# A change to a kernel

A Trainium2 kernel in raw Bass. Each change is traced through the code before it is run; then its result is given, and at the end why.

## The inputs

From the reference program:

~~~python
kernel_name = 'mk_adj_preln_d4_adj_r2_d3ea9e'
~~~

The reference program's inputs, by name, type and shape:

~~~text
x: float32 [8, 1024, 256]
adj: float32 [8, 1024, 1024]
L0_gnn_Wq_w: float32 [256, 256]
L0_gnn_Wq_b: float32 [256]
L0_gnn_Wk_w: float32 [256, 256]
L0_gnn_Wk_b: float32 [256]
L0_gnn_Wv_w: float32 [256, 256]
L0_gnn_Wv_b: float32 [256]
L1_gnn_w: float32 [256, 256]
L2_gnn_W: float32 [256, 512]
L3_gnn_Wv: float32 [256, 256]
L3_gnn_bv: float32 [256]
L3_gnn_aw: float32 [512, 1]
L3_gnn_ab: float32 [1]
L3_gnn_Wk: float32 [3, 256, 256]
L3_gnn_bk: float32 [3, 256]
~~~

## The kernel

This version passes the check below. Parts that the changes do not touch are left out, as marked.

~~~python
from contextlib import ExitStack
import concourse.bass as bass
from concourse import mybir
F32 = mybir.dt.float32
F32R = mybir.dt.float32r
ALU = mybir.AluOpType
ACT = mybir.ActivationFunctionType
P = 128
B, N, D = 8, 1024, 256
NB = N // P
FB = D // P
CH = 512
BPC = CH // P
NT = NB * (N // CH)
NV = NT // 2
RW = D + 2
ACCS = 4
S_BANK = 4
HRING = 3
R3_RING = 3
RING = 3
LN_EPS, DEG_EPS, SUM_EPS = 1e-5, 1e-6, 1e-12
LNS = 4 * NB
RES = 5 * NB
ENDS = {0: BPC, BPC: BPC + 1, BPC + 1: NB}
DEN = NB + len(ENDS)
RDEN = 2 * len(ENDS) + 1
L0, L1, L2, L3A, L3B = (NB * k for k in range(5))
BLOCKS_PE = "O4 T0 O5 T1 J0 O6 T2 J1 T3 J2 O7 T4 J3 T5 J4 F0 T6 J5 F1 T7 J6 F2 J7 F3 F4 F5 F6 F7"
BLOCKS_ACT = "N0 H0 N1 N2 H1 R0 N3 H2 R1 N4 H3 R2 N5 H4 R3 N6 H5 R4 H6 R5 N7 H7 R6 R7"
BLOCKS_DVE = ("X0 S0 X1 S1 X2 S2 H0 X3 S3 H1 X4 S4 R0 H2 R1 X5 S5 H3 X6 S6 R2 H4 R3 X7 S7 H5 R4 H6 R5 "
              "H7 R6 R7 Q0")
WEIGHTS_PE = ("O4 T0 O5 T1 J0 O6 T2 J1 I0 T3 J2 T4 I1 O7 J3 I2 T5 I3 G0 J4 G1 T6 J5 I4 T7 J6 G2 I5 J7 "
              "G3 I6 G4 I7 G5 V0 G6 V1 V2 V3 G7 V4 V5 V6 V7")
WEIGHTS_ACT = ("N0 H0 N1 N2 H1 R0 N3 H2 R1 N4 H3 R2 N5 H4 R3 N6 C0 N7 H5 G0 R4 H6 E0 H7 G1 R5 R6 E1 W0 "
               "G2 R7 E2 C1 W1 G3 E3 G4 W2 E4 G5 W3 E5 W4 E6 G6 W5 E7 W6 G7 W7 K0 K1 K2 K3")
WEIGHTS_DVE = ("X0 S0 X1 S1 X2 S2 H0 X3 S3 H1 X4 S4 R0 H2 R1 X5 S5 H3 X6 S6 R2 H4 X7 S7 R3 L0 H5 R4 H6 "
               "L1 H7 P0 R5 R6 L2 P1 R7 W0 L3 P2 W1 L4 P3 W2 L5 P4 W3 L6 P5 W4 L7 D0 Y0 Y1 Y2 Y3 P6 W5 "
               "P7 W6 W7")
WEIGHTS_POOL = "N0 N1 N2 N3 N4 N5 N6 N7 S0 S1 S2 S3 S4 K4 K5 K6 K7 S5 S6 S7 B0 B1"
TAIL_PE = "E0 E1 T4 E2 T5 E3 J4 T6 J5 T7 F4 J6 F5 J7 F6 F7"
TAIL_ACT = "N4 N5 H4 N6 H5 N7 R4 H6 R5 H7 R6 R7"
TAIL_DVE = "X4 S4 X5 X6 S5 X7 S6 S7 H4 H5 R4 H6 R5 H7 R6 R7"
FIRST_ACT = "N0 N1 N2 H0 H1 N3 H2 N4 H3 N5 H4 N6 H5 N7 H6 H7"
LAST_PE = "T0 T1 E0 E1 E2 T2 E3 T3 F4 T4 F5 T5 F6 T6 F7 T7 O4 t0 t1 O5 t2 O6 t3 O7"
LAST_ACT = "N0 N1 N2 H0 H1 K4 K5 K6 K7 N3 H2 N4 H3 N5 H4 N6 H5 N7 H6 H7 t0 t1 t2 t3"
LAST_DVE = ("S0 S1 S2 K0 K1 K2 K3 S3 S4 D4 Y4 D5 Y5 H0 Y6 Y7 H1 S5 H2 S6 H3 S7 H4 H5 H6 X0 H7 X1 X2 "
            "X3 X4 t0 t1 X5 t2 X6 t3 X7")
def gnn_program(nc, x_d, adjT_d, Wq_d, Wk_d, bq_d, bk_d, WvT_d, bv_d, w1_d, w2_d,
                wv3T_d, bv3_d, aw_d, ab_d, wk2_d, wk10_d, bk3_d, out_d):
    ctx = ExitStack()
    with ctx:
        def sb(name, shape, dt=F32):
            return ctx.enter_context(nc.sbuf_tensor(name, shape, dt))
        def sem(name):
            return ctx.enter_context(nc.semaphore(name))
        KB = 1024
        base = -(-nc.sbuf_base // 32) * 32
        sb("slab", [P, 108 * KB // 4])
        def at(name, shape, dt, off):
            return nc.alloc_sbuf_tensor_at(name, shape, dt, offset=base + off)
        a_hi = at("a_hi", [P, NB, N], F32R, 0)
        a_lo = at("a_lo", [P, NB, N], F32R, 32 * KB)
        a_work = at("a_work", [P, NB, N], F32, 32 * KB)
        t_hi = at("t_hi", [P, FB, N], F32R, 64 * KB)
        t_lo = at("t_lo", [P, FB, N], F32R, 72 * KB)
# ... lines 67 to 75 left out
        wq_raw = at("wq_raw", [P, FB, D], F32, 0)
        wk_raw = at("wk_raw", [P, FB, D], F32, 2 * KB)
        wv_raw = at("wv_raw", [P, FB, D], F32, 32 * KB)
        w1_raw = at("w1_raw", [P, FB, D], F32, 34 * KB)
        wv3_raw = at("wv3_raw", [P, FB, D], F32, 8 * KB)
        wk2_raw = at("wk2_raw", [P, FB, D], F32, 36 * KB)
        w2_raw = at("w2_raw", [P, FB, 2 * D], F32, 38 * KB)
        wk10_raw = at("wk10_raw", [P, FB, 2 * D], F32, 42 * KB)
        bk3_raw = at("bk3_raw", [P, 3, D], F32, 46 * KB)
        bq_raw = at("bq_raw", [P, FB], F32, 23 * KB)
        bk_raw = at("bk_raw", [P, FB], F32, 23 * KB + 32)
        bv3_raw = at("bv3_raw", [P, FB], F32, 23 * KB + 64)
        aw_raw = at("aw_raw", [P, 2, FB], F32, 23 * KB + 96)
        ab_raw = at("ab_raw", [P, 1], F32, 23 * KB + 128)
        bb = at("bb", [P, 2, FB], F32, 23 * KB + 160)
        aws = at("aws", [P, FB], F32, 23 * KB + 192)
        ones = at("ones", [P, P], F32, 24 * KB)
        sums = at("sums", [P, 2], F32, 25 * KB)
        bk_two = at("bk_two", [P, D], F32, 49 * KB)
        x_in = sb("x_in", [P, NB, D])
        x = sb("x", [P, NB, D])
        r_hi = [sb(f"r{k}_hi", [P, NB, RW], F32R) for k in range(2)]
        r_lo = [sb(f"r{k}_lo", [P, NB, D], F32R) for k in range(2)]
        adj_in = sb("adj_in", [P, 2, 2, CH])
        wm = [sb(f"wm_{s}", [P, FB, D], F32R) for s in ("hi", "lo")]
        wv = [sb(f"wv_{s}", [P, FB, RW], F32R) for s in ("hi", "lo")]
        w1 = [sb(f"w1_{s}", [P, FB, D], F32R) for s in ("hi", "lo")]
        w2 = [sb(f"w2_{s}", [P, FB, 2 * D], F32R) for s in ("hi", "lo")]
        wk2 = [sb(f"wk2_{s}", [P, FB, RW], F32R) for s in ("hi", "lo")]
        wk10 = [sb(f"wk10_{s}", [P, FB, 2 * D], F32R) for s in ("hi", "lo")]
        bv_row = sb("bv_row", [P, D])
# ... lines 107 to 111 left out
        mv = sb("mv", [P, NB, 2])
        ve = sb("ve", [P, NB])
        rstd = sb("rstd", [P, NB])
        nmr = sb("nmr", [P, NB])
        minus_half = sb("minus_half", [P, 1])
        tc = sb("tc", [P, FB])
        g0 = sb("g0", [P, 1])
        s0 = sb("s0", [P, 1])
# ... lines 120 to 123 left out
        esi = sb("esi", [P, NB])
        rden = sb("rden", [P, NB])
        ps = ctx.enter_context(nc.psum_tensor("ps", [P, 8, CH], F32))
        w_loaded, w_more_loaded = sem("w_loaded"), sem("w_more_loaded")
        x_loaded, stored = sem("x_loaded"), sem("stored")
        adj_loaded = [sem("adj_loaded0"), sem("adj_loaded1")]
        setup_v, setup_p, setup_a, setup_pe = sem("setup_v"), sem("setup_p"), sem("setup_a"), sem("setup_pe")
        bn_done, mv_done = sem("bn_done"), sem("mv_done")
        ve_done, rstd_done, nmr_done = sem("ve_done"), sem("rstd_done"), sem("nmr_done")
        xb_done = sem("xb_done")
        h_done, hthi_done = sem("h_done"), sem("hthi_done")
        tr_done = sem("tr_done")
        htlo_done = sem("htlo_done")
# ... lines 137 to 147 left out
        gh_done, g1_done, own_done = sem("gh_done"), sem("g1_done"), sem("own_done")
        ghi_done, glo_done, glo_late_done = sem("ghi_done"), sem("glo_done"), sem("glo_late_done")
        SETUP_BB = 2 + 2 + 1 + 3
        SETUP_T = SETUP_BB + (2 + 1 + 2) * FB
        SETUP_V = SETUP_T + 2 * FB + 4
        SETUP_P = 3 + 5 + 2
        WEIGHTS = ((wv, wv_raw), (w1, w1_raw), (w2, w2_raw), (wk2, wk2_raw), (wk10, wk10_raw))
        R_OF = {L0: 0, L1: 1, L2: 0, L3A: 1, L3B: 0}
        N_W, N_W_MORE = 8, 7
        def tr_bank(l, j):
            return 7 if j % 2 == 0 or (l == 1 and j < BPC) else 5
        def pj_bank(l, j):
            if l == 0:
                return (6, 7)[j % 2]
            return 6 if j % 2 == 0 or (l == 1 and j < BPC) else 4
        def last_use(bank, l, j):
            q = l * NB + j
            return next((p + 1 for p in range(q - 1, -1, -1) if bank(*divmod(p, NB)) == bank(l, j)), 0)
        T_BANKS = (7, 5, 7, 5)
        SI_BANKS = (0, 1)
        GH_BANKS = (2, 3, 7, 6, 5, 4, 7, 6)
        NEXT = 4
        def term(which, j):
            return terms[:, which + j // BPC, j % BPC]
        def bank_of(k):
            return slice(k.start % ACCS, k.start % ACCS + k.stop - k.start)
        def blk(j):
            return slice(j * P, (j + 1) * P)
        def pair(v):
            c, m = v // (NB // 2), v % (NB // 2) * 2
            return slice(m, m + 2), chunk(c)
        def chunk(c):
            return slice(c * CH, (c + 1) * CH)
        block = ctx.enter_context(nc.Block())
        @block.sync
        def _(sp):
            def halves(w):
                return w.rearrange("(a p) n -> p a n", p=P)
            def load_x(i):
                sp.dma_start(x_in[:], x_d[i].rearrange("(j p) d -> p j d", p=P)).then_inc(x_loaded, 16)
            def load_adj(i, s):
                c, pair_of = s % 8 // 4, s % 4
                src = adjT_d[i].rearrange("(a m p) n -> a p m n", m=2, p=P)[pair_of][:, :, chunk(c)]
                sp.dma_start(adj_in[:, s % 2], src).then_inc(adj_loaded[s % 2], 16)
            def freed(i, s):
                if s <= 9:
                    sp.wait_ge(mul_done, i * NT + 2 * (s - 1))
                    sp.wait_ge(alo_done, i * NV + s - 1)
                else:
                    sp.wait_ge(mul3_done, i * NV + s - 9)
            def graph(i, more):
                for s in range(2, 8):
                    freed(i, s)
                    load_adj(i, s)
                sp.wait_ge(res_read, i * RES + L1)
                if more:
                    load_x(i + 1)
                for s in range(8, 16):
                    freed(i, s)
                    load_adj(i, s)
                if more:
                    for s in range(16, 18):
                        freed(i, s)
                        load_adj(i + 1, s - 16)
                for j, end in ((0, 4), (4, 8)) if more else ((0, 4), (4, 6), (6, 7), (7, 8)):
                    store(i, j, end)
            def store(i, j, end):
                sp.wait_ge(out_done, i * NB + end)
                sp.dma_start(out_d[i].rearrange("(j p) d -> p j d", p=P)[:, j:end],
                             x[:, j:end]).then_inc(stored, 16)
            for dst, src in (
                (wk_raw[:], halves(Wk_d)), (wq_raw[:], halves(Wq_d)), (bq_raw[:], bq_d), (bk_raw[:], bk_d),
                (wv3_raw[:], halves(wv3T_d)), (bv3_raw[:], bv3_d), (aw_raw[:], aw_d),
                (ab_raw[:], ab_d.partition_broadcast(P)),
            ):
                sp.dma_start(dst, src).then_inc(w_loaded, 16)
            load_x(0)
            for k, (dst, src) in enumerate((
                (wv_raw[:], halves(WvT_d)), (bv_row[:], bv_d.partition_broadcast(P)),
                (w1_raw[:], halves(w1_d)), (w2_raw[:], halves(w2_d)), (wk2_raw[:], halves(wk2_d)),
                (wk10_raw[:], halves(wk10_d)), (bk3_raw[:], bk3_d.partition_broadcast(P)),
            )):
                sp.dma_start(dst, src).then_inc(w_more_loaded, 16)
                if k == 1:
                    for s in range(2):
                        load_adj(0, s)
            for i in range(B):
                graph(i, i + 1 < B)
            sp.wait_ge(stored, 16 * (1 + 2 * (B - 1) + 4))
        @block.gpsimd
        def _(pool):
            gp = nc.gpsimd
            gp.memset(ident[:], 0.0).then_inc(setup_p, 1)
            gp.memset(minus_half[:], -0.5).then_inc(setup_p, 1)
            pool.wait_ge(setup_p, 2)
            gp.affine_select(out=ident[:], in_=ident[:], compare_op=ALU.not_equal, fill=1.0, base=0,
                             pattern=[[-1, P]], channel_multiplier=1).then_inc(setup_p, 1)
            def rstds(i, l, j):
                q = l * NB + j + 1
                pool.wait_ge(mv_done, i * LNS + q)
                gp.tensor_scalar(ve[:, j:j + 1], mv[:, j, 1:2], LN_EPS, 1.0, ALU.add, ALU.mult).then_inc(ve_done, 1)
                pool.wait_ge(ve_done, i * LNS + q)
                gp.tensor_tensor(rstd[:, j:j + 1], ve[:, j:j + 1], minus_half[:], ALU.pow).then_inc(rstd_done, 1)
                pool.wait_ge(rstd_done, i * LNS + q)
                gp.tensor_scalar(nmr[:, j:j + 1], mv[:, j, 0:1], rstd[:, j:j + 1], -1.0,
                                 ALU.mult, ALU.mult).then_inc(nmr_done, 1)
            def own3(i, c):
                pool.wait_ge(g1_done, i * NB + (c + 1) * BPC)
                gp.tensor_tensor(terms[:, OWN + c], terms[:, OWN + c],
                                 bk_row[:].unsqueeze(1).broadcast_to([P, BPC, D]), ALU.add).then_inc(own_done, 1)
            def split_g(i, j):
                pool.wait_ge(ghi_done, i * NB + j + 1)
                gp.tensor_tensor(r_lo[0][:, j, 0:D], term(G1, j), r_hi[0][:, j, 0:D].bitcast(F32),
                                 ALU.subtract).then_inc(glo_late_done, 1)
            for j in range(NB):
                rstds(0, 0, j)
            steps = [3]
            def link(ins):
                steps[0] += 1
                ins.then_inc(setup_p, 1)
                pool.wait_ge(setup_p, steps[0])
            pool.wait_ge(w_more_loaded, 16 * N_W_MORE)
            for k, ((hi, lo), raw) in enumerate(WEIGHTS):
                width = raw.shape[2]
                pool.wait_ge(setup_a, k + 1)
                link(gp.tensor_tensor(lo[:, :, 0:width], raw[:], hi[:, :, 0:width].bitcast(F32), ALU.subtract))
            link(gp.tensor_tensor(bk_two[:], bk3_raw[:, 0], bk3_raw[:, 1], ALU.add))
            link(gp.tensor_tensor(bk_row[:], bk_two[:], bk3_raw[:, 2], ALU.add))
            assert steps[0] == SETUP_P
            for i in range(B):
                for v in range(NV):
                    for j in range(2 * v, min(2 * v + 2, NB)):
                        pool.wait_ge(h_done, i * LNS + j + 1)
                        gp.tensor_tensor(x_in[:, j], x_in[:, j], bv_row[:], ALU.add).then_inc(xb_done, 1)
                    for j in {4: (0, 1, 2), 5: (3,)}.get(v, ()):
                        rstds(i, 1, j)
                for j in range(BPC, NB):
                    rstds(i, 1, j)
                for j in range(NB):
                    rstds(i, 2, j)
                for what, j in WEIGHTS_POOL.split():
                    if what == "S":
                        if i + 1 < B:
                            rstds(i, NEXT, int(j))
                    else:
                        {"N": lambda i, j: rstds(i, 3, j), "B": own3, "K": split_g}[what](i, int(j))
        @block.scalar
        def _(act):
            sc = nc.scalar
            def norm(i, l, j):
                q = l * NB + j + 1
                act.wait_ge(nmr_done, i * LNS + q)
                if q > HRING:
                    act.wait_ge(tr_done, i * LNS + q - HRING)
                src = x_in if l in (0, NEXT) else x
                sc.activation(h[:, (q - 1) % HRING], src[:, j], ACT.Relu, bias=nmr[:, j:j + 1],
                              scale=rstd[:, j:j + 1]).then_inc(h_done, 1)
            def ht(i, l, j):
                act.wait_ge(tr_done, i * LNS + l * NB + j + 1)
                sc.copy(ht_hi[:, :, blk(j)],
                        ps[:, tr_bank(l, j), 0:D].rearrange("p (a n) -> p a n", a=FB)).then_inc(hthi_done, 1)
            def right(i, l, j):
                k = l % 2
                act.wait_ge(pj_done, i * LNS + l * NB + j + 1)
                if l == 2:
                    sc.copy(term(OWN, j), ps[:, pj_bank(l, j), D:2 * D])
                if l == 3:
                    if j >= R3_RING:
                        act.wait_ge(rlo_done, i * LNS + l * NB + j - R3_RING + 1)
                        act.wait_ge(sj_done, i * NB + j - R3_RING + 1)
                        act.wait_ge(si_done, i * NB + j - R3_RING + 1)
                    sc.copy(r3[:, j % R3_RING], ps[:, pj_bank(l, j), 0:D + 2]).then_inc(r3_done, 1)
                    sc.activation(esi[:, j:j + 1], ps[:, pj_bank(l, j), D + 1:D + 2], ACT.Exp,
                                  scale=-0.2).then_inc(esi_done, 1)
                sc.copy(r_hi[k][:, j, 0:D], ps[:, pj_bank(l, j), 0:D]).then_inc(rhi_done, 1)
            def adj_hi(i, v):
                mb, n = pair(v)
                act.wait_ge(adj_loaded[v % 2], i * 128 + 16 * (v // 2 + 1))
                sc.copy(a_hi[:, mb, n], adj_in[:, v % 2]).then_inc(ahi_done, 1)
            def t_split(i, l, v):
                db, c = v // 2, v % 2
                act.wait_ge(tp_done, i * 4 + l + v + 1)
                sc.activation(t_hi[:, db, chunk(c)], ps[:, T_BANKS[v]], ACT.Identity,
                              bias=tc[:, db:db + 1]).then_inc(thi_done, 1)
            def weighed(i, t):
                c, m = divmod(t, NB)
                if m == NB - 1:
                    act.wait_ge(res_done, i * RES + (c + 1) * BPC)
                else:
                    act.wait_ge(pv_done, i * (NT - 2) + t - c + 1)
            def expo(i, t):
                m = t % NB
# ... lines 340 to 346 left out
            def p_split(i, t):
                act.wait_ge(mul_done, i * NT + t + 1)
                sc.copy(p_hi[:, t % RING], p_work[:, t % RING]).then_inc(phi_done, 1)
            def si_copy(i, c):
                act.wait_ge(si_done, i * NB + (c + 1) * BPC)
                sc.mul(si8[:, chunk(c)], ps[:, SI_BANKS[c]], 0.8).then_inc(si_read, 1)
# ... lines 353 to 367 left out
            def g_split(i, j):
                act.wait_ge(res_read, i * RES + L3A + j + 1)
                sc.copy(r_hi[0][:, j, 0:D], term(G1, j)).then_inc(ghi_done, 1)
            AFTER = {9: [(norm, 0)], 10: [(norm, 1), (norm, 2)], 11: [(ht, 0)],
# ... lines 372 to 376 left out
                     "K": lambda i, l, j: g_split(i, j), "t": t_split}
            for what, j in FIRST_ACT.split():
                steps[what](0, 0, int(j))
            act.wait_ge(w_more_loaded, 16 * N_W_MORE)
            for (hi, lo), raw in WEIGHTS:
                sc.copy(hi[:, :, 0:raw.shape[2]], raw[:]).then_inc(setup_a, 1)
            act.wait_ge(setup_v, SETUP_T)
            for v in range(4):
                t_split(0, 0, v)
            act.wait_ge(setup_v, SETUP_V)
            for i in range(B):
                right(i, 0, 0)
# ... lines 389 to 410 left out
        def _(dve):
            ve_ = nc.vector
            steps = [0]
            def link(ins):
                steps[0] += 1
                ins.then_inc(setup_v, 1)
                dve.wait_ge(setup_v, steps[0])
            def split(w, dst, src):
                link(ve_.tensor_copy(dst(w[0]), src))
                link(ve_.tensor_tensor(dst(w[1]), src, dst(w[0]).bitcast(F32), ALU.subtract))
# ... lines 421 to 425 left out
            link(ve_.memset(ones[:], 1.0))
            def stats(i, l, j):
                q = l * NB + j + 1
                if l in (0, NEXT):
                    if j == 0:
                        dve.wait_ge(x_loaded, i * 16 + (16 if l == 0 else 32))
                elif l == 3:
                    dve.wait_ge(x2_done, i * NB + j + 1)
                else:
                    dve.wait_ge(res_read, i * RES + (l - 1) * NB + j + 1)
                src = x_in if l in (0, NEXT) else x
                ve_.bn_stats(bn[:, j], src[:, j]).then_inc(bn_done, 1)
                dve.wait_ge(bn_done, i * LNS + q)
                ve_.bn_aggr(mv[:, j], bn[:, j]).then_inc(mv_done, 1)
            def ht(i, l, j):
                dve.wait_ge(hthi_done, i * LNS + l * NB + j + 1)
                ve_.tensor_tensor(ht_lo[:, :, blk(j)], ps[:, tr_bank(l, j), 0:D].rearrange("p (a n) -> p a n", a=FB),
                                  ht_hi[:, :, blk(j)].bitcast(F32), ALU.subtract).then_inc(htlo_done, 1)
            def right(i, l, j):
                k = l % 2
                dve.wait_ge(rhi_done, i * LNS + l * NB + j + 1)
                last = ps[:, pj_bank(l, j), D:D + 1]
                if l == 0:
                    ve_.tensor_scalar(g[:, j:j + 1], last, g0[:], None, ALU.add)
                ve_.tensor_tensor(r_lo[k][:, j, 0:D], ps[:, pj_bank(l, j), 0:D],
                                  r_hi[k][:, j, 0:D].bitcast(F32), ALU.subtract).then_inc(rlo_done, 1)
# ... lines 452 to 459 left out
            def res0(i, j):
# ... lines 461 to 465 left out
                    dve.wait_ge(rden_done, i * RDEN + n + 1)
                if j == 0:
                    dve.wait_ge(stored, i * 32 + 16)
                dve.wait_ge(xb_done, i * NB + j + 1)
                ve_.scalar_tensor_tensor(out=x[:, j], in0=ps[:, j % ACCS, 0:D], scalar=rden[:, j:j + 1],
                                         in1=x_in[:, j], op0=ALU.mult, op1=ALU.add).then_inc(res_read, 1)
            def res1(i, j):
                dve.wait_ge(res_done, i * RES + L1 + j + 1)
                ve_.tensor_scalar(den[:, j:j + 1], ps[:, j % ACCS, D:D + 1], DEG_EPS, None,
                                  ALU.max).then_inc(den_done, 1)
                ve_.tensor_tensor(x[:, j], ps[:, j % ACCS, 0:D], x[:, j], ALU.add).then_inc(res_read, 1)
            def divide2(i, _):
                dve.wait_ge(den_done, i * DEN + NB)
                ve_.reciprocal(rden[:], den[:]).then_inc(rden_done, 1)
# ... lines 480 to 512 left out
            def adj_loads(i, s):
                dve.wait_ge(adj_loaded[s % 2], i * 128 + 16 * (s // 2 + 1))
# ... lines 515 to 525 left out
            def split_adj(i, v):
                mb, n = pair(v)
                if (i, v) == (0, 0):
                    dve.wait_ge(setup_p, SETUP_P)
                dve.wait_ge(ahi_done, i * NV + v + 1)
                ve_.tensor_tensor(a_lo[:, mb, n], adj_in[:, v % 2], a_hi[:, mb, n].bitcast(F32),
                                  ALU.subtract).then_inc(alo_done, 1)
# ... lines 533 to 550 left out
            AFTER = {8: [(stats, 0)], 9: [(stats, 1), (stats, 2)], 10: [(stats, 3)], 11: [(ht, 0)],
                     12: [(ht, 1), (right, 0)], 13: [(ht, 2), (right, 1)], 14: [(ht, 3), (right, 2)],
                     15: [(right, 3)]}
            def t_split(i, l, v):
                db, c = v // 2, v % 2
                dve.wait_ge(thi_done, i * 4 + l + v + 1)
                ve_.scalar_tensor_tensor(out=t_lo[:, db, chunk(c)], in0=ps[:, T_BANKS[v]],
                                         scalar=tc[:, db:db + 1], in1=t_hi[:, db, chunk(c)].bitcast(F32),
                                         op0=ALU.add, op1=ALU.subtract).then_inc(tlo_done, 1)
            dve.wait_ge(w_loaded, 16 * N_W)
            link(ve_.tensor_tensor(bb[:, 0], bq_raw[:], bk_raw[:], ALU.mult))
            link(ve_.tensor_tensor(aws[:], aw_raw[:, 0], aw_raw[:, 1], ALU.add))
            link(ve_.tensor_tensor(bb[:, 1], bv3_raw[:], aws[:], ALU.mult))
            assert steps[0] == SETUP_BB
            for j in range(NB):
                stats(0, 0, j)
            dve.wait_ge(setup_pe, 1)
            for fb in range(FB):
                split(wm, lambda w: w[:, fb], ps[:, fb, 0:D])
                link(ve_.tensor_copy(tc[:, fb:fb + 1], ps[:, 2 + fb, 1:2]))
                ht(0, 0, 2 * fb)
                ht(0, 0, 2 * fb + 1)
            for fb in range(FB):
                split(wv, lambda w: w[:, fb, D:D + 1], ps[:, 2 + fb, 0:1])
            assert steps[0] == SETUP_T
            for j in range(4, NB):
                ht(0, 0, j)
            t_split(0, 0, 0)
            for fb in range(FB):
                split(wk2, lambda w: w[:, fb, D:D + 2], ps[:, 2 + fb, 2:4])
            t_split(0, 0, 1)
            link(ve_.tensor_copy(sums[:, 0:1], ps[:, 4, 0:1]))
            link(ve_.tensor_copy(sums[:, 1:2], ps[:, 4, 1:2]))
            link(ve_.tensor_copy(g0[:], sums[:, 0:1]))
            link(ve_.tensor_tensor(s0[:], sums[:, 1:2], ab_raw[:], ALU.add))
            assert steps[0] == SETUP_V
            t_split(0, 0, 2)
            t_split(0, 0, 3)
            ve_.memset(u[:, 0, 0:1], 0.0).then_inc(stored, 16)
            for i in range(B):
                right(i, 0, 0)
# ... lines 592 to 617 left out
        @block.tensor
        def _(pe):
            mm = nc.tensor.matmul
            pe.wait_ge(w_loaded, 16 * N_W)
            pe.wait_ge(setup_v, SETUP_BB)
            for fb in range(FB):
                for ob in range(FB):
                    mm(ps[:, fb, 0:D], wk_raw[:, ob, blk(fb)], wq_raw[:, ob], start=ob == 0, stop=ob == 1)
                for w, vec, col in ((wk_raw, bq_raw[:].unsqueeze(1), 0), (wq_raw, bk_raw[:].unsqueeze(1), 1),
                                    (wv3_raw, aw_raw[:], 2)):
                    for ob in range(FB):
                        mm(ps[:, 2 + fb, col:col + vec.shape[1]], w[:, ob, blk(fb)], vec[:, :, ob],
                           start=ob == 0 and col == 0, stop=ob == 1, skip_group_check=True)
            pe.wait_ge(setup_p, 3)
            for ob in range(FB):
                last = mm(ps[:, 4, 0:2], ones[:], bb[:, :, ob], start=ob == 0, stop=ob == 1)
            last.then_inc(setup_pe, 1)
            def three(out, a_hi_, a_lo_, b_hi, b_lo, first, last):
                mm(out, a_hi_, b_hi, start=first, stop=False)
                mm(out[:, 0:b_lo.shape[-1]], a_hi_, b_lo, start=False, stop=False)
                return mm(out, a_lo_, b_hi, start=False, stop=last)
            def tr(i, l, j):
                q = l * NB + j
                pe.wait_ge(h_done, i * LNS + q + 1)
                if last_use(tr_bank, l, j):
                    pe.wait_ge(htlo_done, i * LNS + last_use(tr_bank, l, j))
                for fb in range(FB):
                    last = nc.tensor.transpose(ps[:, tr_bank(l, j), blk(fb)], h[:, q % HRING, blk(fb)], ident[:])
                last.then_inc(tr_done, 1)
            def pj(i, l, j):
                q = l * NB + j
                w = (wv, w1, w2, wk2)[l]
                width = w[0].shape[2]
                pe.wait_ge(htlo_done, i * LNS + q + 1)
                if (l, j) == (0, 1):
                    pe.wait_ge(tlo_done, i * 4 + 3)
                if l == 3 and j >= 2:
                    pe.wait_ge(rhi_done, i * LNS + last_use(pj_bank, l, j))
                elif last_use(pj_bank, l, j):
                    pe.wait_ge(rlo_done, i * LNS + last_use(pj_bank, l, j))
                if l == 1 and j == 0:
                    pe.wait_ge(setup_v, SETUP_V)
                    pe.wait_ge(setup_p, SETUP_P)
                for fb in range(FB):
                    last = three(ps[:, pj_bank(l, j), 0:width], ht_hi[:, fb, blk(j)], ht_lo[:, fb, blk(j)],
                                 w[0][:, fb], w[1][:, fb], fb == 0, fb == FB - 1)
                last.then_inc(pj_done, 1)
            def agg(i, a, m, j, wait=None):
                k = R_OF[a]
                n = a + j
                if m == 0 and n >= ACCS and n - L3A not in range(ACCS):
                    pe.wait_ge(res_read, i * RES + n - ACCS + 1)
                width = D if a in (L2, L3B) else RW
                last = three(ps[:, j % ACCS, 0:width], a_hi[:, m, blk(j)], a_lo[:, m, blk(j)],
                             r_hi[k][:, m, 0:width], r_lo[k][:, m, 0:D], m == 0, m == NB - 1)
                if m == NB - 1:
                    last.then_inc(res_done, 1)
# ... lines 675 to 681 left out
            def single(i, a, j):
                for m in range(NB):
                    agg(i, a, m, j)
# ... lines 685 to 733 left out
            def early(i, a, j):
                if j == 0:
                    if a == L3B:
                        pe.wait_ge(glo_done, i * BPC + BPC)
                    else:
                        pe.wait_ge(rlo_done, i * LNS + a + BPC)
                        pe.wait_ge(alo_done, i * NV + NV)
                for m in range(BPC):
                    agg(i, a, m, j)
            def t_product(i, l, v):
                db, c = v // 2, v % 2
                pe.wait_ge(htlo_done, i * LNS + l * NB + NB)
                if v >= 2:
                    pe.wait_ge(tlo_done, i * 4 + l + v - 1)
                for fb in range(FB):
                    last = three(ps[:, T_BANKS[v]], wm[0][:, fb, blk(db)], wm[1][:, fb, blk(db)],
                                 ht_hi[:, fb, chunk(c)], ht_lo[:, fb, chunk(c)], fb == 0, fb == FB - 1)
                last.then_inc(tp_done, 1)
            def si_row(i, j):
                c = j // BPC
                pe.wait_ge(r3_done, i * NB + j + 1)
                if j % BPC == 0:
                    pe.wait_ge(res_read, i * RES + L2 + BPC + SI_BANKS[c] + 1)
                nc.tensor.transpose(ps[:, SI_BANKS[c], blk(j % BPC)],
                                    r3[:, j % R3_RING, D + 1:D + 2].broadcast_to([P, P]),
                                    ident[:]).then_inc(si_done, 1)
# ... lines 760 to 772 left out
            def weighed(i, v):
                c = v // (NB // 2)
                if v == 0:
                    pe.wait_ge(g1_done, i * NB + 2)
                    pe.wait_ge(si_read, i * 2 + 2)
                pe.wait_ge(rlo_done, i * LNS + 3 * NB + min(2 * v + 2, NB))
                pe.wait_ge(wlo_done, i * NV + v + 1)
                for m in range(2 * v % NB, 2 * v % NB + 2):
                    for j in range(c * BPC, (c + 1) * BPC):
                        agg(i, L3A, m, j)
            AFTER = {10: [(tr, 0)], 11: [(tr, 1), (pj, 0)], 12: [(tr, 2), (pj, 1)],
                     13: [(tr, 3), (pj, 2)], 14: [(pj, 3)]}
            for j in range(NB):
                tr(0, 0, j)
            pe.wait_ge(setup_v, SETUP_T)
            for v in range(4):
                t_product(0, 0, v)
            pe.wait_ge(setup_p, 3 + 1)
            for i in range(B):
                pj(i, 0, 0)
                pj(i, 0, 1)
# ... lines 794 to 811 left out
def kernel(x, adj, L0_gnn_Wq_w, L0_gnn_Wq_b, L0_gnn_Wk_w, L0_gnn_Wk_b, L0_gnn_Wv_w, L0_gnn_Wv_b,
# ... lines 813 to 816 left out
    def col(v):
        return np.asarray(v).reshape(-1, P).T
    def row(v):
        return np.asarray(v).reshape(1, -1)
# ... lines 821 to 836 left out
    args = [nc.dram_tensor(n, a.shape, mybir.dt.from_np(a.dtype), kind="ExternalInput").ap()
            for n, a in arrays.items()]
    out = nc.dram_tensor("out_dram", (B, N, D), F32, kind="ExternalOutput").ap()
# ... lines 840 to 843 left out
~~~

## The check

Each version is built for the chip and then run in the instruction-level simulator with its race detector on. The run must end, and the outputs must be finite and agree with the reference within bounds. A version can fail by a data race, a semaphore race, a deadlock, NaN or inf, wrong values, a read of memory that it has not written, or a refusal by the build. The simulator fills memory that was never written with NaN and refuses most reads of bytes that still belong to an earlier tile. The race detector takes semaphore waits and drains, with what follows from them, as order. Queue order serves between TensorE's matmuls and transposes, except in the row-tile case below; on another engine it does not order a compute instruction's write after an earlier compute instruction's read, whatever the distance. It also counts as data races, when nothing orders them, two engines on one PSUM bank and 32-partition quadrant, reads included; two matmuls from different row tiles of one tiling mode into one bank and quadrant; and two Pool instructions in which different Q7 cores both read or both write the same 16 partitions, the cores being counted from each operand's start partition. A wait on an engine's compute instruction covers its earlier compute instructions. Most reads of SBUF or PSUM bytes last written under another tensor's name are refused, padding included.

## Change 1, to the kernel above

~~~diff
--- before.py
+++ after.py
@@ -41,7 +41,9 @@
 TAIL_PE = "E0 E1 T4 E2 T5 E3 J4 T6 J5 T7 F4 J6 F5 J7 F6 F7"
 TAIL_ACT = "N4 N5 H4 N6 H5 N7 R4 H6 R5 H7 R6 R7"
 TAIL_DVE = "X4 S4 X5 X6 S5 X7 S6 S7 H4 H5 R4 H6 R5 H7 R6 R7"
-FIRST_ACT = "N0 N1 N2 H0 H1 N3 H2 N4 H3 N5 H4 N6 H5 N7 H6 H7"
+FIRST_PE = "M0 M1 T0 T1 a0 T2 b0 T3 c0 T4 a1 T5 b1 t0 t1 T6 c1 T7 o0 t2 t3"
+FIRST_ACT = "N0 N1 N2 H0 H1 N3 H2 N4 H3 N5 H4 N6 H5 N7 t0 H6 t1 H7 t2 t3"
+FIRST_DVE = "S0 S1 S2 S3 S4 S5 S6 S7 B0 H0 H1 M0 H2 M1 H3 H4 H5 C0 t0 H6 t1 H7 V0 t2 t3"
 LAST_PE = "T0 T1 E0 E1 E2 T2 E3 T3 F4 T4 F5 T5 F6 T6 F7 T7 O4 t0 t1 O5 t2 O6 t3 O7"
 LAST_ACT = "N0 N1 N2 H0 H1 K4 K5 K6 K7 N3 H2 N4 H3 N5 H4 N6 H5 N7 H6 H7 t0 t1 t2 t3"
 LAST_DVE = ("S0 S1 S2 K0 K1 K2 K3 S3 S4 D4 Y4 D5 Y5 H0 Y6 Y7 H1 S5 H2 S6 H3 S7 H4 H5 H6 X0 H7 X1 X2 "
@@ -56,7 +58,7 @@
             return ctx.enter_context(nc.semaphore(name))
         KB = 1024
         base = -(-nc.sbuf_base // 32) * 32
-        sb("slab", [P, 108 * KB // 4])
+        sb("slab", [P, 124 * KB // 4])
         def at(name, shape, dt, off):
             return nc.alloc_sbuf_tensor_at(name, shape, dt, offset=base + off)
         a_hi = at("a_hi", [P, NB, N], F32R, 0)
@@ -76,12 +78,12 @@
         wq_raw = at("wq_raw", [P, FB, D], F32, 0)
         wk_raw = at("wk_raw", [P, FB, D], F32, 2 * KB)
         wv_raw = at("wv_raw", [P, FB, D], F32, 32 * KB)
-        w1_raw = at("w1_raw", [P, FB, D], F32, 34 * KB)
+        w1_raw = at("w1_raw", [P, FB, D], F32, 108 * KB)
         wv3_raw = at("wv3_raw", [P, FB, D], F32, 8 * KB)
-        wk2_raw = at("wk2_raw", [P, FB, D], F32, 36 * KB)
-        w2_raw = at("w2_raw", [P, FB, 2 * D], F32, 38 * KB)
-        wk10_raw = at("wk10_raw", [P, FB, 2 * D], F32, 42 * KB)
-        bk3_raw = at("bk3_raw", [P, 3, D], F32, 46 * KB)
+        wk2_raw = at("wk2_raw", [P, FB, D], F32, 110 * KB)
+        w2_raw = at("w2_raw", [P, FB, 2 * D], F32, 112 * KB)
+        wk10_raw = at("wk10_raw", [P, FB, 2 * D], F32, 116 * KB)
+        bk3_raw = at("bk3_raw", [P, 3, D], F32, 120 * KB)
         bq_raw = at("bq_raw", [P, FB], F32, 23 * KB)
         bk_raw = at("bk_raw", [P, FB], F32, 23 * KB + 32)
         bv3_raw = at("bv3_raw", [P, FB], F32, 23 * KB + 64)
@@ -90,12 +92,11 @@
         bb = at("bb", [P, 2, FB], F32, 23 * KB + 160)
         aws = at("aws", [P, FB], F32, 23 * KB + 192)
         ones = at("ones", [P, P], F32, 24 * KB)
-        sums = at("sums", [P, 2], F32, 25 * KB)
-        bk_two = at("bk_two", [P, D], F32, 49 * KB)
+        bk_two = at("bk_two", [P, D], F32, 123 * KB)
         x_in = sb("x_in", [P, NB, D])
-        x = sb("x", [P, NB, D])
+        x = at("x", [P, NB, D], F32, 108 * KB)
         r_hi = [sb(f"r{k}_hi", [P, NB, RW], F32R) for k in range(2)]
-        r_lo = [sb(f"r{k}_lo", [P, NB, D], F32R) for k in range(2)]
+        r_lo = [sb("r0_lo", [P, NB, D], F32R), at("r1_lo", [P, NB, D], F32R, 116 * KB)]
         adj_in = sb("adj_in", [P, 2, 2, CH])
         wm = [sb(f"wm_{s}", [P, FB, D], F32R) for s in ("hi", "lo")]
         wv = [sb(f"wv_{s}", [P, FB, RW], F32R) for s in ("hi", "lo")]
@@ -113,6 +114,7 @@
         ve = sb("ve", [P, NB])
         rstd = sb("rstd", [P, NB])
         nmr = sb("nmr", [P, NB])
+        neg = sb("neg", [P, NB])
         minus_half = sb("minus_half", [P, 1])
         tc = sb("tc", [P, FB])
         g0 = sb("g0", [P, 1])
@@ -124,10 +126,13 @@
         esi = sb("esi", [P, NB])
         rden = sb("rden", [P, NB])
         ps = ctx.enter_context(nc.psum_tensor("ps", [P, 8, CH], F32))
-        w_loaded, w_more_loaded = sem("w_loaded"), sem("w_more_loaded")
+        qk_loaded, w_loaded, wv_loaded, bv_loaded, w_more_loaded = (
+            sem("qk_loaded"), sem("w_loaded"), sem("wv_loaded"), sem("bv_loaded"), sem("w_more_loaded"))
+        x_first = [sem(f"x_first{k}") for k in range(4)]
+        neg_done = sem("neg_done")
         x_loaded, stored = sem("x_loaded"), sem("stored")
         adj_loaded = [sem("adj_loaded0"), sem("adj_loaded1")]
-        setup_v, setup_p, setup_a, setup_pe = sem("setup_v"), sem("setup_p"), sem("setup_a"), sem("setup_pe")
+        setup_v, setup_p, setup_pe = sem("setup_v"), sem("setup_p"), sem("setup_pe")
         bn_done, mv_done = sem("bn_done"), sem("mv_done")
         ve_done, rstd_done, nmr_done = sem("ve_done"), sem("rstd_done"), sem("nmr_done")
         xb_done = sem("xb_done")
@@ -148,12 +153,14 @@
         gh_done, g1_done, own_done = sem("gh_done"), sem("g1_done"), sem("own_done")
         ghi_done, glo_done, glo_late_done = sem("ghi_done"), sem("glo_done"), sem("glo_late_done")
         SETUP_BB = 2 + 2 + 1 + 3
-        SETUP_T = SETUP_BB + (2 + 1 + 2) * FB
-        SETUP_V = SETUP_T + 2 * FB + 4
-        SETUP_P = 3 + 5 + 2
+        SETUP_M = SETUP_BB + 2 * FB
+        SETUP_T = SETUP_M + 1 + 2
+        SETUP_V = SETUP_T + 2 + 2
+        SETUP_WV = 3 + 2
+        SETUP_P = SETUP_WV + 2 * 4 + 2
         WEIGHTS = ((wv, wv_raw), (w1, w1_raw), (w2, w2_raw), (wk2, wk2_raw), (wk10, wk10_raw))
         R_OF = {L0: 0, L1: 1, L2: 0, L3A: 1, L3B: 0}
-        N_W, N_W_MORE = 8, 7
+        N_QK, N_W, N_W_MORE = 2, 6, 5
         def tr_bank(l, j):
             return 7 if j % 2 == 0 or (l == 1 and j < BPC) else 5
         def pj_bank(l, j):
@@ -164,6 +171,7 @@
             q = l * NB + j
             return next((p + 1 for p in range(q - 1, -1, -1) if bank(*divmod(p, NB)) == bank(l, j)), 0)
         T_BANKS = (7, 5, 7, 5)
+        T_FIRST = (0, 1, 0, 1)
         SI_BANKS = (0, 1)
         GH_BANKS = (2, 3, 7, 6, 5, 4, 7, 6)
         NEXT = 4
@@ -178,11 +186,11 @@
             return slice(m, m + 2), chunk(c)
         def chunk(c):
             return slice(c * CH, (c + 1) * CH)
+        def halves(w):
+            return w.rearrange("(a p) n -> p a n", p=P)
         block = ctx.enter_context(nc.Block())
         @block.sync
         def _(sp):
-            def halves(w):
-                return w.rearrange("(a p) n -> p a n", p=P)
             def load_x(i):
                 sp.dma_start(x_in[:], x_d[i].rearrange("(j p) d -> p j d", p=P)).then_inc(x_loaded, 16)
             def load_adj(i, s):
@@ -215,22 +223,16 @@
                 sp.wait_ge(out_done, i * NB + end)
                 sp.dma_start(out_d[i].rearrange("(j p) d -> p j d", p=P)[:, j:end],
                              x[:, j:end]).then_inc(stored, 16)
+            for k in range(4):
+                sp.dma_start(x_in[:, 2 * k:2 * k + 2],
+                             x_d[0].rearrange("(j p) d -> p j d", p=P)[:, 2 * k:2 * k + 2]).then_inc(x_first[k], 16)
+            for s in range(2):
+                load_adj(0, s)
             for dst, src in (
-                (wk_raw[:], halves(Wk_d)), (wq_raw[:], halves(Wq_d)), (bq_raw[:], bq_d), (bk_raw[:], bk_d),
-                (wv3_raw[:], halves(wv3T_d)), (bv3_raw[:], bv3_d), (aw_raw[:], aw_d),
-                (ab_raw[:], ab_d.partition_broadcast(P)),
-            ):
-                sp.dma_start(dst, src).then_inc(w_loaded, 16)
-            load_x(0)
-            for k, (dst, src) in enumerate((
-                (wv_raw[:], halves(WvT_d)), (bv_row[:], bv_d.partition_broadcast(P)),
                 (w1_raw[:], halves(w1_d)), (w2_raw[:], halves(w2_d)), (wk2_raw[:], halves(wk2_d)),
                 (wk10_raw[:], halves(wk10_d)), (bk3_raw[:], bk3_d.partition_broadcast(P)),
-            )):
+            ):
                 sp.dma_start(dst, src).then_inc(w_more_loaded, 16)
-                if k == 1:
-                    for s in range(2):
-                        load_adj(0, s)
             for i in range(B):
                 graph(i, i + 1 < B)
             sp.wait_ge(stored, 16 * (1 + 2 * (B - 1) + 4))
@@ -259,21 +261,40 @@
                 pool.wait_ge(ghi_done, i * NB + j + 1)
                 gp.tensor_tensor(r_lo[0][:, j, 0:D], term(G1, j), r_hi[0][:, j, 0:D].bitcast(F32),
                                  ALU.subtract).then_inc(glo_late_done, 1)
-            for j in range(NB):
-                rstds(0, 0, j)
+            def rstds_first(k):
+                n = slice(k.start, k.stop)
+                count = k.stop - k.start
+                pool.wait_ge(mv_done, k.stop)
+                gp.tensor_scalar(ve[:, n], mv[:, n, 1], LN_EPS, 1.0, ALU.add, ALU.mult).then_inc(ve_done, count)
+                gp.tensor_scalar(neg[:, n], mv[:, n, 0], -1.0, 1.0, ALU.mult, ALU.mult).then_inc(neg_done, count)
+                pool.wait_ge(ve_done, k.stop)
+                gp.tensor_tensor(rstd[:, n], ve[:, n], minus_half[:].broadcast_to([P, count]),
+                                 ALU.pow).then_inc(rstd_done, count)
+                pool.wait_ge(neg_done, k.stop)
+                pool.wait_ge(rstd_done, k.stop)
+                gp.tensor_tensor(nmr[:, n], neg[:, n], rstd[:, n], ALU.mult).then_inc(nmr_done, count)
+            rstds_first(range(0, 2))
+            rstds_first(range(2, 4))
+            rstds_first(range(4, 8))
             steps = [3]
             def link(ins):
                 steps[0] += 1
                 ins.then_inc(setup_p, 1)
                 pool.wait_ge(setup_p, steps[0])
-            pool.wait_ge(w_more_loaded, 16 * N_W_MORE)
             for k, ((hi, lo), raw) in enumerate(WEIGHTS):
                 width = raw.shape[2]
-                pool.wait_ge(setup_a, k + 1)
+                if k == 0:
+                    pool.wait_ge(wv_loaded, 16)
+                elif k == 1:
+                    pool.wait_ge(w_more_loaded, 16 * N_W_MORE)
+                link(gp.tensor_copy(hi[:, :, 0:width], raw[:]))
                 link(gp.tensor_tensor(lo[:, :, 0:width], raw[:], hi[:, :, 0:width].bitcast(F32), ALU.subtract))
+                if k == 0:
+                    assert steps[0] == SETUP_WV
             link(gp.tensor_tensor(bk_two[:], bk3_raw[:, 0], bk3_raw[:, 1], ALU.add))
             link(gp.tensor_tensor(bk_row[:], bk_two[:], bk3_raw[:, 2], ALU.add))
             assert steps[0] == SETUP_P
+            pool.wait_ge(bv_loaded, 16)
             for i in range(B):
                 for v in range(NV):
                     for j in range(2 * v, min(2 * v + 2, NB)):
@@ -294,6 +315,14 @@
         @block.scalar
         def _(act):
             sc = nc.scalar
+            for dst, src, loaded in (
+                (wk_raw[:], halves(Wk_d), qk_loaded), (wq_raw[:], halves(Wq_d), qk_loaded),
+                (wv_raw[:], halves(WvT_d), wv_loaded), (bq_raw[:], bq_d, w_loaded), (bk_raw[:], bk_d, w_loaded),
+                (wv3_raw[:], halves(wv3T_d), w_loaded), (bv3_raw[:], bv3_d, w_loaded), (aw_raw[:], aw_d, w_loaded),
+                (ab_raw[:], ab_d.partition_broadcast(P), w_loaded),
+                (bv_row[:], bv_d.partition_broadcast(P), bv_loaded),
+            ):
+                act.dma_start(dst, src).then_inc(loaded, 16)
             def norm(i, l, j):
                 q = l * NB + j + 1
                 act.wait_ge(nmr_done, i * LNS + q)
@@ -325,9 +354,12 @@
                 act.wait_ge(adj_loaded[v % 2], i * 128 + 16 * (v // 2 + 1))
                 sc.copy(a_hi[:, mb, n], adj_in[:, v % 2]).then_inc(ahi_done, 1)
             def t_split(i, l, v):
-                db, c = v // 2, v % 2
+                db, c = v % 2, v // 2
+                if (i, l, v) == (0, 0, 0):
+                    act.wait_ge(setup_v, SETUP_T)
                 act.wait_ge(tp_done, i * 4 + l + v + 1)
-                sc.activation(t_hi[:, db, chunk(c)], ps[:, T_BANKS[v]], ACT.Identity,
+                bank = (T_FIRST if (i, l) == (0, 0) else T_BANKS)[v]
+                sc.activation(t_hi[:, db, chunk(c)], ps[:, bank], ACT.Identity,
                               bias=tc[:, db:db + 1]).then_inc(thi_done, 1)
             def weighed(i, t):
                 c, m = divmod(t, NB)
@@ -377,12 +409,6 @@
                      "K": lambda i, l, j: g_split(i, j), "t": t_split}
             for what, j in FIRST_ACT.split():
                 steps[what](0, 0, int(j))
-            act.wait_ge(w_more_loaded, 16 * N_W_MORE)
-            for (hi, lo), raw in WEIGHTS:
-                sc.copy(hi[:, :, 0:raw.shape[2]], raw[:]).then_inc(setup_a, 1)
-            act.wait_ge(setup_v, SETUP_T)
-            for v in range(4):
-                t_split(0, 0, v)
             act.wait_ge(setup_v, SETUP_V)
             for i in range(B):
                 right(i, 0, 0)
@@ -426,9 +452,11 @@
             link(ve_.memset(ones[:], 1.0))
             def stats(i, l, j):
                 q = l * NB + j + 1
-                if l in (0, NEXT):
+                if l == 0:
+                    dve.wait_ge(x_first[j // 2], 16)
+                elif l == NEXT:
                     if j == 0:
-                        dve.wait_ge(x_loaded, i * 16 + (16 if l == 0 else 32))
+                        dve.wait_ge(x_loaded, i * 16 + 16)
                 elif l == 3:
                     dve.wait_ge(x2_done, i * NB + j + 1)
                 else:
@@ -466,6 +494,7 @@
                     dve.wait_ge(rden_done, i * RDEN + n + 1)
                 if j == 0:
                     dve.wait_ge(stored, i * 32 + 16)
+                    dve.wait_ge(setup_p, SETUP_P)
                 dve.wait_ge(xb_done, i * NB + j + 1)
                 ve_.scalar_tensor_tensor(out=x[:, j], in0=ps[:, j % ACCS, 0:D], scalar=rden[:, j:j + 1],
                                          in1=x_in[:, j], op0=ALU.mult, op1=ALU.add).then_inc(res_read, 1)
@@ -526,7 +555,7 @@
             def split_adj(i, v):
                 mb, n = pair(v)
                 if (i, v) == (0, 0):
-                    dve.wait_ge(setup_p, SETUP_P)
+                    dve.wait_ge(setup_p, SETUP_WV)
                 dve.wait_ge(ahi_done, i * NV + v + 1)
                 ve_.tensor_tensor(a_lo[:, mb, n], adj_in[:, v % 2], a_hi[:, mb, n].bitcast(F32),
                                   ALU.subtract).then_inc(alo_done, 1)
@@ -552,40 +581,36 @@
                      12: [(ht, 1), (right, 0)], 13: [(ht, 2), (right, 1)], 14: [(ht, 3), (right, 2)],
                      15: [(right, 3)]}
             def t_split(i, l, v):
-                db, c = v // 2, v % 2
+                db, c = v % 2, v // 2
                 dve.wait_ge(thi_done, i * 4 + l + v + 1)
-                ve_.scalar_tensor_tensor(out=t_lo[:, db, chunk(c)], in0=ps[:, T_BANKS[v]],
+                bank = (T_FIRST if (i, l) == (0, 0) else T_BANKS)[v]
+                ve_.scalar_tensor_tensor(out=t_lo[:, db, chunk(c)], in0=ps[:, bank],
                                          scalar=tc[:, db:db + 1], in1=t_hi[:, db, chunk(c)].bitcast(F32),
                                          op0=ALU.add, op1=ALU.subtract).then_inc(tlo_done, 1)
-            dve.wait_ge(w_loaded, 16 * N_W)
-            link(ve_.tensor_tensor(bb[:, 0], bq_raw[:], bk_raw[:], ALU.mult))
-            link(ve_.tensor_tensor(aws[:], aw_raw[:, 0], aw_raw[:, 1], ALU.add))
-            link(ve_.tensor_tensor(bb[:, 1], bv3_raw[:], aws[:], ALU.mult))
-            assert steps[0] == SETUP_BB
-            for j in range(NB):
-                stats(0, 0, j)
-            dve.wait_ge(setup_pe, 1)
-            for fb in range(FB):
+            def biases(i, l, _):
+                dve.wait_ge(w_loaded, 16 * N_W)
+                link(ve_.tensor_tensor(bb[:, 0], bq_raw[:], bk_raw[:], ALU.mult))
+                link(ve_.tensor_tensor(aws[:], aw_raw[:, 0], aw_raw[:, 1], ALU.add))
+                link(ve_.tensor_tensor(bb[:, 1], bv3_raw[:], aws[:], ALU.mult))
+                assert steps[0] == SETUP_BB
+            def m_split(i, l, fb):
+                dve.wait_ge(setup_pe, 1)
                 split(wm, lambda w: w[:, fb], ps[:, fb, 0:D])
-                link(ve_.tensor_copy(tc[:, fb:fb + 1], ps[:, 2 + fb, 1:2]))
-                ht(0, 0, 2 * fb)
-                ht(0, 0, 2 * fb + 1)
-            for fb in range(FB):
-                split(wv, lambda w: w[:, fb, D:D + 1], ps[:, 2 + fb, 0:1])
-            assert steps[0] == SETUP_T
-            for j in range(4, NB):
-                ht(0, 0, j)
-            t_split(0, 0, 0)
-            for fb in range(FB):
-                split(wk2, lambda w: w[:, fb, D:D + 2], ps[:, 2 + fb, 2:4])
-            t_split(0, 0, 1)
-            link(ve_.tensor_copy(sums[:, 0:1], ps[:, 4, 0:1]))
-            link(ve_.tensor_copy(sums[:, 1:2], ps[:, 4, 1:2]))
-            link(ve_.tensor_copy(g0[:], sums[:, 0:1]))
-            link(ve_.tensor_tensor(s0[:], sums[:, 1:2], ab_raw[:], ALU.add))
-            assert steps[0] == SETUP_V
-            t_split(0, 0, 2)
-            t_split(0, 0, 3)
+            def columns(i, l, _):
+                assert steps[0] == SETUP_M
+                dve.wait_ge(setup_pe, 2)
+                link(ve_.tensor_copy(tc[:], ps[:, 2:4, 1]))
+                split(wv, lambda w: w[:, :, D:D + 1], ps[:, 2:4, 0:1])
+                assert steps[0] == SETUP_T
+            def more_columns(i, l, _):
+                split(wk2, lambda w: w[:, :, D:D + 2], ps[:, 2:4, 2:4])
+                dve.wait_ge(setup_pe, 3)
+                link(ve_.tensor_copy(g0[:], ps[:, 4, 0:1]))
+                link(ve_.tensor_tensor(s0[:], ps[:, 4, 1:2], ab_raw[:], ALU.add))
+                assert steps[0] == SETUP_V
+            for what, j in FIRST_DVE.split():
+                {"S": stats, "H": ht, "t": t_split, "B": biases, "M": m_split, "C": columns,
+                 "V": more_columns}[what](0, 0, int(j))
             ve_.memset(u[:, 0, 0:1], 0.0).then_inc(stored, 16)
             for i in range(B):
                 right(i, 0, 0)
@@ -618,26 +643,34 @@
         @block.tensor
         def _(pe):
             mm = nc.tensor.matmul
-            pe.wait_ge(w_loaded, 16 * N_W)
-            pe.wait_ge(setup_v, SETUP_BB)
-            for fb in range(FB):
+            def m_product(fb):
+                pe.wait_ge(qk_loaded, 16 * N_QK)
                 for ob in range(FB):
-                    mm(ps[:, fb, 0:D], wk_raw[:, ob, blk(fb)], wq_raw[:, ob], start=ob == 0, stop=ob == 1)
-                for w, vec, col in ((wk_raw, bq_raw[:].unsqueeze(1), 0), (wq_raw, bk_raw[:].unsqueeze(1), 1),
-                                    (wv3_raw, aw_raw[:], 2)):
-                    for ob in range(FB):
-                        mm(ps[:, 2 + fb, col:col + vec.shape[1]], w[:, ob, blk(fb)], vec[:, :, ob],
-                           start=ob == 0 and col == 0, stop=ob == 1, skip_group_check=True)
-            pe.wait_ge(setup_p, 3)
-            for ob in range(FB):
-                last = mm(ps[:, 4, 0:2], ones[:], bb[:, :, ob], start=ob == 0, stop=ob == 1)
-            last.then_inc(setup_pe, 1)
+                    last = mm(ps[:, fb, 0:D], wk_raw[:, ob, blk(fb)], wq_raw[:, ob], start=ob == 0, stop=ob == 1)
+                if fb == FB - 1:
+                    last.then_inc(setup_pe, 1)
+            def column(k, fb):
+                w, vec, col = ((wk_raw, bq_raw[:].unsqueeze(1), 0), (wq_raw, bk_raw[:].unsqueeze(1), 1),
+                               (wv3_raw, aw_raw[:], 2))[k]
+                pe.wait_ge(w_loaded, 16 * N_W)
+                for ob in range(FB):
+                    last = mm(ps[:, 2 + fb, col:col + vec.shape[1]], w[:, ob, blk(fb)], vec[:, :, ob],
+                              start=ob == 0 and col == 0, stop=ob == 1, skip_group_check=True)
+                if (k, fb) == (2, FB - 1):
+                    last.then_inc(setup_pe, 1)
+            def bias_sums():
+                pe.wait_ge(setup_v, SETUP_BB)
+                for ob in range(FB):
+                    last = mm(ps[:, 4, 0:2], ones[:], bb[:, :, ob], start=ob == 0, stop=ob == 1)
+                last.then_inc(setup_pe, 1)
             def three(out, a_hi_, a_lo_, b_hi, b_lo, first, last):
                 mm(out, a_hi_, b_hi, start=first, stop=False)
                 mm(out[:, 0:b_lo.shape[-1]], a_hi_, b_lo, start=False, stop=False)
                 return mm(out, a_lo_, b_hi, start=False, stop=last)
             def tr(i, l, j):
                 q = l * NB + j
+                if (i, q) == (0, 0):
+                    pe.wait_ge(setup_p, 3)
                 pe.wait_ge(h_done, i * LNS + q + 1)
                 if last_use(tr_bank, l, j):
                     pe.wait_ge(htlo_done, i * LNS + last_use(tr_bank, l, j))
@@ -651,6 +684,9 @@
                 pe.wait_ge(htlo_done, i * LNS + q + 1)
                 if (l, j) == (0, 1):
                     pe.wait_ge(tlo_done, i * 4 + 3)
+                if (i, l, j) == (0, 0, 0):
+                    pe.wait_ge(setup_v, SETUP_T)
+                    pe.wait_ge(setup_p, SETUP_WV)
                 if l == 3 and j >= 2:
                     pe.wait_ge(rhi_done, i * LNS + last_use(pj_bank, l, j))
                 elif last_use(pj_bank, l, j):
@@ -741,12 +777,15 @@
                 for m in range(BPC):
                     agg(i, a, m, j)
             def t_product(i, l, v):
-                db, c = v // 2, v % 2
-                pe.wait_ge(htlo_done, i * LNS + l * NB + NB)
+                db, c = v % 2, v // 2
+                if (i, l, v) == (0, 0, 0):
+                    pe.wait_ge(setup_v, SETUP_M)
+                pe.wait_ge(htlo_done, i * LNS + l * NB + BPC * (c + 1))
                 if v >= 2:
                     pe.wait_ge(tlo_done, i * 4 + l + v - 1)
+                bank = (T_FIRST if (i, l) == (0, 0) else T_BANKS)[v]
                 for fb in range(FB):
-                    last = three(ps[:, T_BANKS[v]], wm[0][:, fb, blk(db)], wm[1][:, fb, blk(db)],
+                    last = three(ps[:, bank], wm[0][:, fb, blk(db)], wm[1][:, fb, blk(db)],
                                  ht_hi[:, fb, chunk(c)], ht_lo[:, fb, chunk(c)], fb == 0, fb == FB - 1)
                 last.then_inc(tp_done, 1)
             def si_row(i, j):
@@ -782,12 +821,18 @@
                         agg(i, L3A, m, j)
             AFTER = {10: [(tr, 0)], 11: [(tr, 1), (pj, 0)], 12: [(tr, 2), (pj, 1)],
                      13: [(tr, 3), (pj, 2)], 14: [(pj, 3)]}
-            for j in range(NB):
-                tr(0, 0, j)
-            pe.wait_ge(setup_v, SETUP_T)
-            for v in range(4):
-                t_product(0, 0, v)
-            pe.wait_ge(setup_p, 3 + 1)
+            for what, j in FIRST_PE.split():
+                j = int(j)
+                if what == "M":
+                    m_product(j)
+                elif what == "T":
+                    tr(0, 0, j)
+                elif what == "t":
+                    t_product(0, 0, j)
+                elif what == "o":
+                    bias_sums()
+                else:
+                    column("abc".index(what), j)
             for i in range(B):
                 pj(i, 0, 0)
                 pj(i, 0, 1)
~~~

### Trace

1. Hunks in order.
   - FIRST_PE and FIRST_DVE are added, and FIRST_ACT gains t0 to t3.
   - The slab grows from 108 to 124 KB. w1, wk2, w2, wk10 and bk3 raws and bk_two move to 108..124 KB; `x` goes to 108..116 and r1_lo to 116..124. `sums` goes, `neg` comes.
   - New semaphores are qk_loaded, wv_loaded, bv_loaded, x_first[4] and neg_done. setup_a goes.
   - Constants become SETUP_M, T, V, WV and P, plus N_QK, N_W and N_W_MORE. T_FIRST = (0, 1, 0, 1).
   - SP: x in four pieces, adj early, five weight loads. ACT: ten loads.
   - Pool: rstds_first, and both halves of each weight split.
   - t_split and t_product: `db, c = v % 2, v // 2`. The htlo wait becomes `l * NB + BPC * (c + 1)`, with a bank choice.
   - DVE: x_first waits, a SETUP_P wait in res0, SETUP_WV in split_adj, and setup pieces driven by FIRST_DVE.
   - PE: setup split into M, a, b, c and o; waits added in tr and pj; the opening is driven by FIRST_PE.

2. Load counts. qk has 2 loads (32). w_loaded gets bq, bk, wv3, bv3, aw, ab = 6 (96). wv and bv have one each. w_more gets 5 (80). Every wait asks for the full total. Each x_first[k] has one DMA and a wait at 16. `load_x(i + 1)` is now increment i+1 of x_loaded, which matches `i * 16 + 16`.

3. Setup counts. setup_v: 5 printed or implied before the biases, 8 after B0. M0 and M1 add 4, giving 12 = SETUP_M. C0 adds 1+2, giving 15 = SETUP_T. V0 adds 2+2, giving 19 = SETUP_V. setup_p: 3, then 5 = SETUP_WV, then 8 more and 2 more make 15 = SETUP_P. The asserts hold.

4. Do the aliases get overwritten early? `x` covers w1, wk2 and w2 raws. Its first write is in res0, after `dve.wait_ge(setup_p, SETUP_P)`, and Pool has finished all raws at 15. r1_lo covers wk10, bk3 and bk_two. Its first writer is right(0,1,0), which follows pj(0,1,0), and that waits `setup_p, SETUP_P`. a_lo covers wv_raw, whose reads end at setup_p 5, the wait in split_adj. a_hi is written after ACT waits SETUP_V, which follows setup_pe 3, so PE's raw reads, `ones` and ab_raw are finished. Closed. Slab +16 KB against two 8 KB tensors folded in leaves no real growth.

5. rstds_first. The mv waits are 2, 4, 8. ve, neg, rstd and nmr rise by 2, 2, 4, and the ve_done, neg_done and rstd_done waits use k.stop. minus_half is covered by the earlier `setup_p, 2`. The operands are SBUF on Pool, all from partition 0, so each core stays on its own partitions. Increments of 2 and 4 on compute instructions: the Trainium skill's overview lists compute semaphores as stepping by 1, while DMA uses 16. Whether the builder refuses steps of 2 and 4 on Pool is not shown, so a small risk remains.

6. Does the opening deadlock? PE: M0 and M1 need qk only. T0 needs setup_p 3 and h 1. T2 to T5 need htlo 1 to 4. t0 needs setup_v 12 and htlo 4; DVE reaches both through H0 H1 M0 H2 M1 H3. ACT's t0 needs setup_v 15, so C0, so setup_pe 2, so c1. Before c1 PE needs T6: h 7 (N6) and htlo 5 (H4), both ahead of the blocked points. T7 needs N7, ahead of ACT's t0, and htlo 6 (H5), ahead of C0. V0 needs o0, issued after T7. t2 needs htlo 8 and tlo 1; DVE's H7 comes after its t1, which needs ACT's t1 and tp 2. All are reachable.

7. Banks in the opening. M0/M1 use banks 0 and 1, and t0/t1 reuse them after SETUP_M, when both m_splits have read them. t2 waits tlo 1 and t3 waits tlo 2. Columns go to banks 2 and 3, read after setup_pe 2. In column, only col 0's first matmul starts the bank, so columns 1 and 2 land on clear bits, as the Trainium skill's PSUM page describes. Bank 4 is read after setup_pe 3. T6 and T7 in banks 7 and 5 do not meet T_FIRST. pj(0,0,1) takes bank 7 behind tlo 3, after DVE's H7. The first aggregate into bank 1 against t3's reads depends on left-out lines of product and score.

8. The same function also serves later graphs. For l = NEXT the bank is T_BANKS = (7, 5, 7, 5). Before, every v waited htlo at `l * NB + NB`. Now v = 0 and v = 1 both have c = 0 and wait only `l * NB + 4` = 36 for i = 0. The tlo wait starts at v = 2. Which transposes still own banks 7 and 5? tr_bank(4, 6) = 7 and tr_bank(4, 7) = 5.

9. LAST_PE ends `T6 F7 T7 O4 t0 t1 O5`. T7 waits htlo at last_use = 38 (T5's reader). So htlo 39 (T6 read) and 40 (T7 read) are not guaranteed by t_product's own wait.

10. Does O4 cover them? As single(i, L3B, 4), agg has n = 36 and waits res_read 33, which is X0. LAST_DVE runs `H4 H5 H6 X0 H7 X1`. X0 comes after H6, so bank 7 is free before t0. That half of the suspicion closes by `pe.wait_ge(res_read, i * RES + n - ACCS + 1)`.

11. Bank 5 and t1. X0 comes before H7. H7 consists of ACT's `sc.copy(ht_hi..., ps[:, tr_bank(l, j), 0:D]...)` and DVE's tensor_tensor on the same bank. t1 then starts `three(ps[:, bank], ...)` with bank 5. Its only wait is htlo 36, already met. No wait between T7 and t1 in the printed code reaches htlo 40 or res_read 34. O5, whose wait of 34 (X1) would cover H7, is issued after t1. A wait covering H7 cannot sit before T7, because H7 needs T7's tr_done. ACT reads bank 5 for ht(0,4,7) while PE may write it, across all quadrants. The Trainium skill's PSUM page says two engines on one bank and quadrant collide and must be guarded by a semaphore. The O entry's dispatch is left out, but no hunk touches it.

12. Could ht_hi data also be wrong? t1 reads chunk 0 of ht, blocks 0 to 3, ready at 36; t2 waits 40. The operands are sound, and the fault lies only in the PSUM bank.

13. Weighing. The counts, aliases and opening order close. t1 in the tail of graph 0 writes bank 5 with no order against T7's two readers, on every schedule as far as semaphores go. The change shortened that wait while giving new banks only to the first call. The forecast is a data race, with a small chance that left-out lines supply an order or that the builder objects to the increments.

Verdict before the run: it fails with a data race (chance of passing: 12 in 100).

### Result

The version failed with a data race.

~~~text
PsumBankConflict: PSUM bank conflict (core 0): PE WRITE(ps) and the earlier Activation READ(ps) both use PSUM bank 5, partitions 0-31, and nothing orders them: the earlier instruction is Activation instruction #232 and engine PE is only synchronized with Activation instructions through #231.
Prior Instruction I-2749 : ACT TensorCopy wait:S[tr_done]>=40 out=[dt.float32r@ht_hi_60_set+896:[[2048, 128], [1024, 2], [1, 128]]] in=[dt.float32@ps_set+2560:[[4096, 128], [1, 256]]]  update:S[hthi_done]++1
Current Instruction I-12600 :  PE Matmult wait:S[htlo_done]>=36 out=[dt.float32@ps_set+2560:[[4096, 128], [1, 512]]] in=[dt.float32r@ht_hi_60_set:[[2048, 128], [1, 512]], dt.float32r@wm_hi_set+128:[[512, 128], [1, 128]]] start_tensor_calc=True stop_tensor_calc=False tile_size=(128, 128) tile_position=(0, 0) 
~~~

## Trying a fix

Step 11 of the trace found it. I-12600 is t1 of LAST_PE: its wait is `htlo_done` 36 and its `wm_hi` offset 128 is db = 1. I-2749 is H7's `sc.copy`, behind `tr_done` 40, on bank 5. A repair must hold t1 until `htlo_done` 40.

~~~diff
--- before.py
+++ after.py
@@ -782,4 +782,6 @@
                     pe.wait_ge(setup_v, SETUP_M)
                 pe.wait_ge(htlo_done, i * LNS + l * NB + BPC * (c + 1))
+                if l == NEXT and v < 2:
+                    pe.wait_ge(htlo_done, i * LNS + l * NB + NB - 1 + v)
                 if v >= 2:
                     pe.wait_ge(tlo_done, i * 4 + l + v - 1)
~~~

For l = NEXT, t0 now waits for `htlo_done` 39 and t1 for 40 in graph 0, the last readers of banks 7 and 5; each DVE step follows its ACT copy, so both readers are covered. H7 needs only T7 and X0, and O4 already waits for X0, so no cycle appears. The opening keeps its shorter waits. The remaining risk is a later fault in left-out consumers of the reordered t blocks. Chance of passing: 87 in 100.

The patched version passed the check.

The run confirms that holding t1 until 40 removes the race; the patched version was not run on a chip. It cures the fault and keeps the opening's shorter waits. It gives up t1's overlap with H7. The wait of 39 for t0 likely repeats what O4 gives, which rests on the left-out dispatch. "A repair must hold t1 until `htlo_done` 40" is too strict: any order of t1 after both readers in H7 would serve, and so would a bank that no other engine is using. No other printed place needs mending.

## Why change 1 failed

A write to a PSUM bank and 32-partition quadrant needs an order, such as a wait, that covers the last reads there by other engines. Before the change, `l * NB + NB` gave this to t0 and t1, and the `tlo_done` wait gives it to t2 and t3. In the opening the shorter wait serves, because `T_FIRST` moves the products to banks 0 and 1 and the wait for `SETUP_M` covers the readers there. At `NEXT` it leaves t1 on bank 5 without cover. Two engines that meet at the same time on one bank and quadrant raise PSUM_COLLISION, and the reader mostly gets wrong data, so a chip would be exposed too (not run).

The trace in hindsight. The forecast was right. Step 8 decided it with the shortened wait, and step 11 followed it to bank 5 and t1. The waits of 38 and 33 in steps 9 and 10 also recount correctly. Step 9 is wrong that `LAST_PE` ends at O5: `t2 O6 t3 O7` follow, and nothing rests on this.

Step 10 rested on X0 raising `res_read`, which happens in left-out lines, and on the unprinted dispatch of O. Step 7 left bank 1 after t3 open. The patched version keeps those lines and passes, as it keeps the increments of 2 and 4 doubted in step 5, so the simulator and the build accept both.

To carry over. When a product's wait is shortened because its opening call gets new PSUM banks, recompute the wait for every other call of the same function, against the last readers of the banks those calls still use.
